# A change to a kernel

A Trainium2 kernel in raw Bass. Each change is traced through the code before it is run; then its result is given, and at the end why.

## The inputs

From the reference program:

~~~python
kernel_name = 'mk_gnn_preln_d1_gnn_r32_4bff94'
_drawn_inputs = setup_inputs
def setup_inputs(seed: int=0):
    np.random.seed(seed)
    _w = jnp.asarray
    def _rec_inputs():
        import jax
        import jax.numpy as jnp
        _gk = jax.random.key(seed)
        x = -1.686e-05 + 1 * jax.random.normal(jax.random.fold_in(_gk, 1), (3125, 160), jnp.float32)
        _s = jax.random.randint(jax.random.fold_in(_gk, 2), (25000,), 0, 3125, jnp.int32)
        _d = jax.random.randint(jax.random.fold_in(_gk, 3), (25000,), 0, 3125, jnp.int32)
        _loop = jnp.arange(3125, dtype=jnp.int32)
        src = jnp.concatenate([_s, _d, _loop])
        dst = jnp.concatenate([_d, _s, _loop])
        _o = jnp.argsort(dst, stable=True)
        src = src[_o]
        dst = dst[_o]
        edge_attr_4 = -0.000107899 + 1.00008 * jax.random.normal(jax.random.fold_in(_gk, 11), (53125, 4), jnp.float32)
        edge_attr_8 = jax.random.uniform(jax.random.fold_in(_gk, 12), (53125, 8), jnp.float32, 0.0, 1)
        return (x, src, dst, edge_attr_4, edge_attr_8)
    x, src, dst, edge_attr_4, edge_attr_8 = _rec_inputs()
    def _L0_gnn_setup():
        import jax, jax.numpy as jnp
        import numpy as np
        N = 50000
        E = 25000
        MUL0 = 64
        MUL1 = 32
        NB = 8
        HID = 64
        WNUM = MUL0 + MUL0 + MUL1 + MUL1
        D_IN = MUL0 + 3 * MUL1
        AVG_DEG = E / N
        key = jax.random.key(seed)
        ks = jax.random.split(key, 16)
        p = lambda i, s: jax.random.normal(ks[i], s, jnp.float32)
        return {'node_features': p(0, (N, D_IN)), 'edge_sh': p(1, (E, 4)), 'edge_embed': jax.random.uniform(ks[2], (E, NB), jnp.float32), 'W1_s': p(3, (MUL0, MUL0)), 'W1_v': p(4, (MUL1, MUL1)), 'fc_w1': p(5, (NB, HID)), 'fc_b1': jnp.zeros((HID,), jnp.float32), 'fc_w2': p(6, (HID, WNUM)) * 0.1, 'fc_b2': jnp.zeros((WNUM,), jnp.float32), 'W2_s': p(7, (96, 96)), 'W2_v': p(8, (96, MUL1)), 'Wsc_s': p(9, (MUL0, 96)), 'Wsc_v': p(10, (MUL1, MUL1)), 'edge_index': jax.random.randint(ks[11], (2, E), 0, N)}
    _L0_gnn_all = _L0_gnn_setup()
    _L0_gnn_in = {k: v for k, v in _L0_gnn_all.items() if k in ('W1_s', 'W1_v', 'fc_w1', 'fc_b1', 'fc_w2', 'fc_b2', 'W2_s', 'W2_v', 'Wsc_s', 'Wsc_v')}
    del _L0_gnn_all
    return {'x': x, 'src': src, 'dst': dst, 'edge_attr_4': edge_attr_4, 'edge_attr_8': edge_attr_8, 'L0_gnn_W1_s': _L0_gnn_in['W1_s'], 'L0_gnn_W1_v': _L0_gnn_in['W1_v'], 'L0_gnn_fc_w1': _L0_gnn_in['fc_w1'], 'L0_gnn_fc_b1': _L0_gnn_in['fc_b1'], 'L0_gnn_fc_w2': _L0_gnn_in['fc_w2'], 'L0_gnn_fc_b2': _L0_gnn_in['fc_b2'], 'L0_gnn_W2_s': _L0_gnn_in['W2_s'], 'L0_gnn_W2_v': _L0_gnn_in['W2_v'], 'L0_gnn_Wsc_s': _L0_gnn_in['Wsc_s'], 'L0_gnn_Wsc_v': _L0_gnn_in['Wsc_v']}
def setup_inputs(seed=0):
    import zlib
    import numpy as np
    out = dict(_drawn_inputs(seed))
    spreads = {'L0_gnn_fc_b1': (0.0, 0.1), 'L0_gnn_fc_b2': (0.0, 0.1)}
    factors = {}
    for name, (base, spread) in spreads.items():
        noise = np.random.default_rng([zlib.crc32(name.encode()), seed]).standard_normal(out[name].shape)
        drawn = base * np.exp(spread * noise) if base else spread * noise
        out[name] = jnp.asarray(drawn.astype(out[name].dtype))
    for name, factor in factors.items():
        out[name] = (out[name] * factor).astype(out[name].dtype)
    return out
~~~

## The kernel

This version passes the check below. Parts that the changes do not touch are left out, as marked.

~~~python
from contextlib import ExitStack
import concourse.bass as bass
from concourse import mybir
F32 = mybir.dt.float32
I32 = mybir.dt.int32
ALU = mybir.AluOpType
ACT = mybir.ActivationFunctionType
AX = mybir.AxisListType
N = 3125
E = 53125
D = 160
S0, V0, NC = 64, 32, 3
VD = V0 * NC
NB, HID, WN = 8, 64, 192
TE = 128
QT = 4
NQ = -(-E // (TE * QT))
NT = NQ * QT
EP = NT * TE
SLOTS = 4
NI = NQ // SLOTS
WIN = 12
AC = 4
NTN = 125
NN = N // NTN
WIDE = 112
G = 5
# ... lines 28 to 34 stand in the diff
RAW_FROM = 2
NR = NI - RAW_FROM
RG = 6
HEAD_RAW = 2
assert NR % RG == 0
NS, ROWS = 4, 11
SLOW_FROM = NI - NS
assert NI * SLOTS == NQ and NN * NTN == N and NG * G == NN and NI - LEAD == NN - 2
def build(nc, x, src_t, src_q, dst_t, dst_q, sh_t, emb_t, w1s, w1v, fc1, fb1, fc2, fb2, w2s, w2v, wscs, wscv, out):
    ctx = ExitStack()
    with ctx:
        def sb(name, shape, dt=F32):
            return ctx.enter_context(nc.sbuf_tensor(name, shape, dt))
        def sem(name):
            return ctx.enter_context(nc.semaphore(name))
        x_flat = sb("x_sb", [NTN, NN * D])
        z_flat = sb("z_sb", [NTN, NN * D])
        hT_flat = sb("hT", [VD, NN * 2 * NTN])
        x_sb = x_flat.rearrange("p (t d) -> p t d", d=D)
        z_sb = z_flat.rearrange("p (t d) -> p t d", d=D)
        hT = hT_flat.rearrange("p (t a n) -> p t a n", a=2, n=NTN)
        wo_v = sb("wo_v", [VD, V0])
        wo_s = sb("wo_s", [128, 96])
        w_s = sb("w_s", [VD, S0 + 96])
        w_own = sb("w_own", [VD, NC, V0])
        fc1_sb = sb("fc1_sb", [128, 2 * HID])
        emb = sb("emb", [128, SLOTS, 2 * TE])
        fb1_sb = sb("fb1_sb", [2 * HID, 1])
        fc2_sb = sb("fc2_sb", [2 * HID, 2, WN])
        fb2_sb = sb("fb2_sb", [128, WN])
        hid = sb("hid", [128, 2, 2, TE])
        src_sb = sb("src_sb", [128, NT], I32)
        dstrel = sb("dstrel", [128, NT + QT])
        sh_sb = sb("sh_sb", [128, NT + QT, 4])
        iota = sb("iota", [128, WIN])
        M = sb("M", [128, QT, WIN])
        S = sb("S", [128, 2, QT, WIN, 4])
        base = sb("base", [1, NT])
        base_i = sb("base_i", [1, NT], I32)
        widest_i = sb("widest_i", [1, 1], I32)
        agg = sb("agg", [128, (N + WIN) * AC])
        ps = ctx.enter_context(nc.psum_tensor("ps", [128, 8, 512], F32))
        ident = sb("ident", [128, 128])
        w_tab = sb("w_tab", [VD, 128])
        eps = sb("eps", [128, 1])
        slow = sb("slow", [128, NS, D])
        slow_i = sb("slow_i", [1, NS * TE], I32)
        raw_flat = sb("raw", [128, NR * D])
        raw = raw_flat.rearrange("p (r d) -> p r d", d=D)
        raw_stats = sb("raw_stats", [128, NR, 6])
        raw_mv = sb("raw_mv", [128, NR, 2])
        raw_mean = sb("raw_mean", [128, NR])
        raw_rstd = sb("raw_rstd", [128, NR])
        table = nc.dram_tensor("table", [N, D], F32, kind="Internal").ap()
        agg_v = agg[:, 0:N * AC].rearrange("p (n c) -> p n c", c=AC)
        xv = x.rearrange("(t p) d -> p t d", p=NTN)
        tablev = table.rearrange("(t p) d -> p t d", p=NTN)
        def vec(ap):
            return ap.rearrange("p (m c) -> p c m", c=NC)
        tmp = ctx.enter_context(ExitStack())
# ... lines 95 to 101 stand in the diff
        meanvar = sbt("meanvar", [NTN, NN, 2])
        rstd = sbt("rstd", [NTN, NN])
        nmr = sbt("nmr", [NTN, NN])
        w_v_in = sbt("w_v_in", [VD, 2, V0])
        own_c = sbt("own_c", [VD, NC])
        dst_sb = sbt("dst_sb", [128, NT], I32)
        ones = sbt("ones", [NQ, 128])
        diag = sbt("diag", [NQ, NQ, QT])
        dq = sbt("dq", [NQ, QT, TE], I32)
        dmin = sbt("dmin", [NQ, QT])
        dmax = sbt("dmax", [NQ, QT])
        spread = sbt("spread", [NQ, QT])
        qrow = sbt("qrow", [NQ, 1])
        early = sbt("early", [NQ, QT])
        most = sbt("most", [NQ, 1])
        widest = sbt("widest", [1, 1])
        s_x = [sem(f"s_x{g}") for g in range(NG)]
# ... lines 119 to 126 stand in the diff
            sem("s_" + n) for n in ("prod", "sb", "tabw", "own", "scaled", "dve"))
        s_mm, s_minb, s_row, s_base, s_spread, s_ones = (
            sem("s_" + n) for n in ("mm", "minb", "row", "base", "spread", "ones"))
        node_loads = [
            (w_s[0:S0, 0:S0], w1s), (w_s[0:S0, S0:], wscs),
# ... lines 132 to 134 left out
        other_loads = [
# ... lines 136 to 140 left out
        stores = [(0, 6, 3), (6, 12, 6), (12, 18, 9), (18, 22, 11), (22, NN, 13)]
        TABLE_IN = 32 * len(stores)
        def hT_ps(t):
            return ps[0:VD, t % 4, 0:2 * NTN].rearrange("p (a n) -> p a n", a=2)
        def prod_ps(t):
            return ps[0:NTN, 4 + (t // 2) % 3, 256 * (t % 2):256 * (t % 2) + S0 + 128]
# ... lines 147 to 381 stand in the diff
        hr = sb("hr", [128, D])
        hrT = sb("hrT", [VD, 2, TE])
        aggT = sb("aggT", [128, AC, NTN])
        hTt = sb("hTt", [VD, 2, NTN])
        gates = [sb(f"gates{k}", [NTN, V0]) for k in range(3)]
        xh = [sb(f"xh{k}", [NTN, D]) for k in range(3)]
        res = [sb(f"res{k}", [NTN, D]) for k in range(3)]
        p_emb = [sem(f"p_emb{u}") for u in range(SLOTS)]
        p_gath = [sem(f"p_gath{u}") for u in range(SLOTS)]
        p_last = [sem(f"p_last{j}") for j in range(QT)]
        p_slow = [sem(f"p_slow{m}") for m in range(NS)]
        p_hidps, p_hid, p_w, p_prod, p_S, p_out, p_agg, p_win = (
            sem("p_" + n) for n in ("hidps", "hid", "w", "prod", "S", "out", "agg", "win"))
        p_rstat, p_rmv, p_rstd, p_rinv, p_rsub, p_rh = (
            sem("p_" + n) for n in ("rstat", "rmv", "rstd", "rinv", "rsub", "rh"))
        p_prime, p_seed, p_M = (sem("p_" + n) for n in ("prime", "seed", "M"))
        n_cols, n_ps, n_act, n_xh, n_gate, n_res, n_out = (
            sem("n_" + n) for n in ("cols", "ps", "act", "xh", "gate", "res", "out"))
# ... lines 400 to 413 left out
        def out_ps(q):
            bank = 0 if isinstance(q, int) and q == NQ - 2 else 6
            return ps[:, bank, 0:QT * WIN * AC].rearrange("p (j n c) -> p j n c", j=QT, c=AC)
        def last_ps(j):
            lo = WIN * AC * (j % 2) * (j < 2)
            return ps[:, (2, 2, 3, 6)[j], lo:lo + WIN * AC].rearrange("p (n c) -> p n c", c=AC)
# ... lines 420 to 431 stand in the diff
                            sp.wait_ge(p_hidps, q - SLOTS + 1)
                        sp.dma_start(emb[0:2 * NB, u, :], emb_t[:, bass.ds(q * 2 * TE, 2 * TE)]).then_inc(p_emb[u], 16)
                    def store(t):
                        sp.wait_ge(n_res, t + 1)
                        sp.dma_start(out[bass.ds(t * NTN, NTN), :], res[of(t)][:, :]).then_inc(n_out, 16)
                    def indices(n0):
                        n1 = min(n0 + ROWS, NS * TE)
                        return nc.values_load_multi_w_load_instructions(
                            slow_i[0:1, n0:n1], engines=[mybir.EngineType.SP], min_val=0, max_val=N - 1,
                            skip_runtime_bounds_check_because="src lies in [0, N)")[1]
                    def rows(n0, idx):
                        for k, r in enumerate(idx):
                            m, p = (n0 + k) // TE, (n0 + k) % TE
                            sp.dma_start(slow[p:p + 1, m, :], table[bass.ds(r, 1), :]).then_inc(p_slow[m], 16)
                    for i in range(NI):
                        for u in range(SLOTS):
                            step(i, u)
                            if i == 1 and u == 0:
                                sp.wait_ge(s_slow, 16 * NS)
                                sp.wait_ge(s_tabw, TABLE_IN)
# ... lines 452 to 459 left out
                                store(i - LEAD - 1)
                    store(NN - 3)
                    store(NN - 2)
                    sp.wait_ge(n_res, NN)
                    sp.dma_start(out[N - NTN:N - NTN + WIDE, :], res[2][0:WIDE, :]).then_inc(n_out, 16)
# ... lines 465 to 470 stand in the diff
                        if q >= SLOTS:
                            pool.wait_ge(p_prod, q - SLOTS + 1)
                            pool.wait_ge(p_w, q - 1)
                        raw_tile = u == SLOTS - 1 and q // SLOTS >= RAW_FROM
                        slow_tile = u == 1 and q // SLOTS >= SLOW_FROM
                        for j in range(QT - raw_tile - slow_tile):
                            t = q * QT + j
                            arrived = p_gath[u] if q < NQ - 1 else p_last[j]
                            nc.gpsimd.indirect_dma_start(
                                gath[:, u, j, :], None, table,
                                bass.IndirectOffsetOnAxis(ap=src_sb[:, t:t + 1], axis=0)).then_inc(arrived, 16)
                    for u in range(SLOTS):
                        pool.wait_ge(p_gath[u], landed(NI - 1 - u // (SLOTS - 1), u))
                    for j in range(QT - 1):
# ... lines 485 to 490 stand in the diff
                            act.wait_ge(n_ps, t)
                        nc.scalar.copy(aggT[:, :, :], agg[:, bass.ds(t * (NTN * AC), NTN * AC)].rearrange(
                            "p (n c) -> p c n", c=AC))
                        nc.scalar.copy(hTt.rearrange("p a n -> p (a n)"),
                                       hT_flat[:, bass.ds(t * (2 * NTN), 2 * NTN)]).then_inc(n_cols, 1)
                    def node_tile(t):
# ... lines 497 to 501 left out
                        nc.scalar.activation(res[k][:, 0:S0], o_ps[k][:, 0:S0], ACT.Silu).then_inc(n_act, 1)
# ... lines 503 to 530 left out
                    def raw_std(g):
                        act.wait_ge(p_rmv, g - HEAD_RAW + 1)
                        sl = slice(g * RG, g * RG + RG)
                        nc.scalar.activation(raw_rstd[:, sl], raw_mv[:, sl, 1], ACT.Sqrt,
                                             bias=eps[:, 0:1]).then_inc(p_rstd, 1)
# ... lines 536 to 547 left out
                    node_columns(NN - 2, (NQ - 2) * QT)
                    node_tile(NN - 2)
                    node_tile(NN - 1)
                    act.wait_ge(n_res, NN)
# ... lines 552 to 557 stand in the diff
                    dve.wait_ge(p_win, 1)
                    nc.vector.tensor_scalar_mul(base_i[:, :], base[:, :], float(AC)).then_inc(p_win, 1)
                    dve.wait_ge(p_win, 2)
                    def matches(q):
# ... lines 562 to 567 left out
                    def selectors(q, u):
                        dve.wait_ge(p_M, q + 1)
                        nc.vector.tensor_tensor(
                            S[:, u % 2, :, :, :], M[:, :, :].unsqueeze(3).broadcast_to([128, QT, WIN, 4]),
                            sh_sb[:, bass.ds(q * QT, QT), :].unsqueeze(2).broadcast_to([128, QT, WIN, 4]),
                            ALU.mult).then_inc(p_S, 1)
                    def products(i, q, u):
                        dve.wait_ge(p_gath[u], landed(i, u))
                        dve.wait_ge(p_w, q + 1)
                        w, g, pu = w_ps(u), gath[:, u, :, :], P[:, u % 2, :, :]
                        nc.vector.tensor_tensor(pu[:, :, 0:128].rearrange("p j (a m) -> p j a m", a=2),
                                                w[:, :, 0:128].rearrange("p j (a m) -> p j a m", a=2),
                                                g[:, :, 0:S0].unsqueeze(2).broadcast_to([128, QT, 2, S0]), ALU.mult)
                        for a in range(2):
                            lo = 128 + V0 * a
                            ins = nc.vector.tensor_tensor(
                                pu[:, :, 128:PC].rearrange("p j (c a m) -> p j c a m", c=NC, a=2)[:, :, :, a, :],
                                w[:, :, lo:lo + V0].unsqueeze(2).broadcast_to([128, QT, NC, V0]),
                                g[:, :, S0:D].rearrange("p j (c m) -> p j c m", c=NC), ALU.mult)
                        ins.then_inc(p_prod, 1)
# ... lines 588 to 638 left out
                    def raw_moments(g):
                        dve.wait_ge(s_raw[g], 16 * RG)
                        for r in range(g * RG, g * RG + RG):
                            nc.vector.bn_stats(raw_stats[:, r, :], raw[:, r, :]).then_inc(p_rstat, 1)
                        dve.wait_ge(p_rstat, (g - HEAD_RAW + 1) * RG)
                        for r in range(g * RG, g * RG + RG):
                            ins = nc.vector.bn_aggr(raw_mv[:, r, :], raw_stats[:, r, :])
                        ins.then_inc(p_rmv, 1)
                    def raw_scale(g):
                        sl = slice(g * RG, g * RG + RG)
                        dve.wait_ge(p_rstd, g - HEAD_RAW + 1)
                        nc.vector.reciprocal(raw_rstd[:, sl], raw_rstd[:, sl])
                        nc.vector.tensor_copy(raw_mean[:, sl], raw_mv[:, sl, 0]).then_inc(p_rinv, 1)
                        dve.wait_ge(p_rinv, g - HEAD_RAW + 1)
# ... lines 653 to 710 left out
                    with dve.Fori(LEAD + 1, SLOW_FROM) as i:
                        for u in range(SLOTS):
                            step(i, u, i - LEAD)
                    for i in range(SLOW_FROM, NI):
                        for u in range(SLOTS):
                            step(i, u, i - LEAD)
# ... lines 717 to 722 stand in the diff
                    def hidden(i, q, u):
                        with_raw = not (isinstance(i, int) and i < RAW_FROM)
                        if with_raw and u == 1:
                            pe.wait_ge(p_rh, i - RAW_FROM + 1)
# ... lines 727 to 729 left out
                        ins = nc.tensor.matmul(hid_ps, fc1_sb[:, :], emb[:, u, :], start=True, stop=True)
                        if with_raw and u == 1:
                            nc.tensor.transpose(rawT_ps[0:S0, 0, :], hr[:, 0:S0], ident[:, :])
                            ins = nc.tensor.transpose(rawT_ps[:, 1, :], hr[:, S0:D], ident[:, :])
                        if with_raw and u == 2:
                            nc.tensor.matmul(raw_ps[:, 0:S0], hrT[0:S0, 0, :], w_s[0:S0, 0:S0], start=True, stop=True)
                            ins = nc.tensor.matmul(raw_ps[:, S0:D], hrT[:, 1, :], w_tab[:, 0:VD], start=True, stop=True)
                        ins.then_inc(p_hidps, 1)
# ... lines 738 to 813 left out
                    pe.wait_ge(p_agg, NT)
                    sums_part(o_ps[2], [agg_v[:, N - NTN:N, k] for k in range(AC)])
            nums = [s.num for s in pass_sems]
            assert max(nums) - min(nums) + 1 == len(nums)
# ... lines 818 to 825 stand in the diff
    from concourse.bass_utils import run_bass_kernel_spmd as run
    a = {k: np.asarray(v) for k, v in inputs.items()}
    pad = EP - E
    src = np.pad(a["src"], (0, pad), mode="edge")
    dst = np.pad(a["dst"], (0, pad), mode="edge")
    sh = np.pad(a["edge_attr_4"], ((0, pad + QT * TE), (0, 0)))
    emb = np.pad(a["edge_attr_8"], ((0, pad), (0, 0))).reshape(NQ, 2, 2, TE, NB).transpose(2, 4, 0, 1, 3)
    emb = emb.reshape(2 * NB, NQ * 2 * TE)
# ... lines 834 to 855 left out
~~~

## The check

Each version is built for the chip and then run in the instruction-level simulator with its race detector on. The run must end, and the outputs must be finite and agree with the reference within bounds. A version can fail by a data race, a semaphore race, a deadlock, NaN or inf, wrong values, a read of memory that it has not written, or a refusal by the build. The simulator fills memory that was never written with NaN and refuses most reads of bytes that still belong to an earlier tile. The race detector takes semaphore waits and drains, with what follows from them, as order. Queue order serves between TensorE's matmuls and transposes, except in the row-tile case below; on another engine it does not order a compute instruction's write after an earlier compute instruction's read, whatever the distance. It also counts as data races, when nothing orders them, two engines on one PSUM bank and 32-partition quadrant, reads included; two matmuls from different row tiles of one tiling mode into one bank and quadrant; and two Pool instructions in which different Q7 cores both read or both write the same 16 partitions, the cores being counted from each operand's start partition. A wait on an engine's compute instruction covers its earlier compute instructions. Most reads of SBUF or PSUM bytes last written under another tensor's name are refused, padding included.

## Change 1, to the kernel above

~~~diff
--- before.py
+++ after.py
@@ -28,7 +28,7 @@
 NG = NN // G
 LEAD = 3
 EPS = 1e-5
-ZEROS, ZERO_DMA = 2048, 8192
+DVE_CLEAR = 8192
 WARM_NODES = 17
 MINB_AT = 20
 PC = 320
@@ -95,7 +95,6 @@
         def sbt(name, shape, dt=F32):
             return tmp.enter_context(nc.sbuf_tensor(name, shape, dt))
         zero = sbt("zero", [128, 1])
-        zeros = sbt("zeros", [128, ZEROS])
         root = sbt("root", [NTN, 1])
         prod = sbt("prod", [NTN, NN, D])
         stats = sbt("stats", [NTN, NN, 6])
@@ -119,8 +118,8 @@
         s_raw = [sem(f"s_raw{g}") for g in range(NR // RG)]
         s_slow, s_src, s_rstat, s_rmv, s_rstd2, s_rinv = (sem("s_" + n) for n in ("slow", "src", "rstat", "rmv", "rstd2", "rinv"))
         s_idx, s_dq, s_wn, s_wo, s_oz = (sem("s_" + n) for n in ("idx", "dq", "wn", "wo", "oz"))
-        s_pz, s_ident, s_iota, s_agg, s_zero, s_clear, s_cact = (
-            sem("s_" + n) for n in ("pz", "ident", "iota", "agg", "zero", "clear", "cact"))
+        s_pz, s_ident, s_iota, s_zero, s_cact, s_clear = (
+            sem("s_" + n) for n in ("pz", "ident", "iota", "zero", "cact", "clear"))
         s_stat, s_std, s_rstd, s_z, s_hT, s_hTsb = (sem("s_" + n) for n in ("stat", "std", "rstd", "z", "hT", "hTsb"))
         s_tstat = sem("s_tstat")
         s_prod, s_sb, s_tabw, s_own, s_scaled, s_dve = (
@@ -147,235 +146,223 @@
         minb_ps, most_ps = ps[:, 7, 0:NT], ps[0:1, 3, 0:NQ]
         def pair_ps(k):
             return ps[0:NTN, 4 + k % 3, :].rearrange("p (t d) -> p t d", d=256)[:, :, 0:D]
-        with nc.Block() as block:
-            @block.sync
-            def _(sp):
-                sp.dma_start(src_sb[:, :], src_t).then_inc(s_src, 16)
-                for g in range(NG):
-                    for lo, hi in ((0, WIDE), (WIDE, NTN)):
-                        sp.dma_start(x_sb[lo:hi, g * G:g * G + G, :], xv[lo:hi, g * G:g * G + G, :]).then_inc(s_x[g], 16)
-                sp.dma_start(dq[:, :, :], dst_q).then_inc(s_dq, 16)
-                sp.dma_start(dst_sb[:, :], dst_t).then_inc(s_idx, 16)
-                for m in range(NS):
-                    t = (SLOW_FROM + m) * SLOTS * QT + 2 * QT - 1
-                    sp.dma_start(slow_i[:, m * TE:m * TE + TE], src_q[t:t + 1, :]).then_inc(s_slow, 16)
-                sp.dma_start(sh_sb[:, :, :], sh_t).then_inc(s_idx, 16)
-                sp.wait_ge(s_agg, 1)
-                for lo in range(0, ZERO_DMA, ZEROS):
-                    sp.dma_start(agg[:, lo:lo + ZEROS], zeros[:, :]).then_inc(s_clear, 16)
-                sp.wait_ge(s_oz, 1)
-                for dst, w in other_loads:
-                    sp.dma_start(dst, w).then_inc(s_wo, 16)
-                for t0, t1, pairs in stores:
-                    sp.wait_ge(s_sb, pairs)
-                    for lo, hi in ((0, WIDE), (WIDE, NTN)):
-                        sp.dma_start(tablev[lo:hi, t0:t1, :], prod[lo:hi, t0:t1, :]).then_inc(s_tabw, 16)
-            @block.gpsimd
-            def _(pool):
-                nc.gpsimd.memset(ident[:, :], 0.0).then_inc(s_ident, 1)
-                pool.wait_ge(s_ident, 1)
-                nc.gpsimd.affine_select(out=ident[:, :], in_=ident[:, :], compare_op=ALU.not_equal, fill=1.0, base=0,
-                                        pattern=[[-1, 128]], channel_multiplier=1).then_inc(s_ident, 1)
-                nc.gpsimd.iota(qrow[:, :], pattern=[[0, 1]], base=0, channel_multiplier=NTN,
-                               allow_small_or_imprecise_dtypes=True).then_inc(s_iota, 1)
-                nc.gpsimd.memset(fc1_sb[:, :], 0.0)
-                nc.gpsimd.memset(fc2_sb[:, :, :], 0.0)
-                nc.gpsimd.memset(wo_s[:, :], 0.0).then_inc(s_oz, 1)
-                nc.gpsimd.memset(dstrel[:, NT:], 0.0)
-                nc.gpsimd.iota(iota[:, :], pattern=[[1, WIN]], base=0, channel_multiplier=0,
-                               allow_small_or_imprecise_dtypes=True).then_inc(s_iota, 1)
-                nc.gpsimd.memset(zeros[:, :], 0.0).then_inc(s_agg, 1)
-                pool.wait_ge(s_src, 16)
-                for r in range(NR):
-                    t = (RAW_FROM + r) * SLOTS * QT + SLOTS * QT - 1
-                    nc.gpsimd.indirect_dma_start(
-                        raw[:, r, :], None, x,
-                        bass.IndirectOffsetOnAxis(ap=src_sb[:, t:t + 1], axis=0)).then_inc(s_raw[r // RG], 16)
-                pool.wait_ge(s_iota, 2)
-                pool.wait_ge(s_agg, 1)
-                pool.wait_ge(s_clear, 16 * (ZERO_DMA // ZEROS))
-            @block.scalar
-            def _(act):
-                for dst, w in node_loads:
-                    act.dma_start(dst, w).then_inc(s_wn, 16)
-                act.wait_ge(s_zero, 2)
-                nc.scalar.activation(root[:, :], eps[0:NTN, :], ACT.Sqrt)
-                nc.scalar.copy(emb[:, :, :], zero[:, 0:1].unsqueeze(2).broadcast_to([128, SLOTS, 2 * TE]))
-                act.wait_ge(s_own, 2)
-                act.wait_ge(s_wn, 16 * len(node_loads))
-                nc.scalar.activation(w_s[0:S0, :], w_s[0:S0, :], ACT.Copy, scale=S0 ** -0.5)
-                for comp in range(NC):
-                    ins = nc.scalar.activation(w_tab[:, V0 * comp:V0 * (comp + 1)], w_v_in[:, 0, :], ACT.Copy,
-                                               scale=own_c[:, comp:comp + 1])
-                ins.then_inc(s_scaled, 1)
-                def h_columns(t):
-                    act.wait_ge(s_hT, t + 1)
-                    nc.scalar.activation(hT[:, t, :, :], hT_ps(t), ACT.Relu).then_inc(s_hTsb, 1)
-                def products(k):
-                    t1 = min(2 * k + 2, NN)
-                    act.wait_ge(s_prod, t1)
-                    nc.scalar.copy(prod[:, 2 * k:t1, :], pair_ps(k)[:, 0:t1 - 2 * k, :]).then_inc(s_sb, 1)
-                def clear(lo, hi):
-                    nc.scalar.copy(agg[:, lo:hi], zero[:, 0:1].broadcast_to([128, hi - lo])).then_inc(s_cact, 1)
-                def std(g):
-                    act.wait_ge(s_stat, g + 1)
-                    sl = slice(g * G, g * G + G)
-                    nc.scalar.activation(rstd[:, sl], meanvar[:, sl, 1], ACT.Sqrt, bias=eps[0:NTN, 0:1]).then_inc(s_std, 1)
-                def raw_std(g):
-                    act.wait_ge(s_rmv, g + 1)
-                    sl = slice(g * RG, g * RG + RG)
-                    nc.scalar.activation(raw_rstd[:, sl], raw_mv[:, sl, 1], ACT.Sqrt, bias=eps[:, 0:1]).then_inc(s_rstd2, 1)
-                std(0)
-                for t in range(NN):
-                    h_columns(t)
-                    if t % G == 2 and t // G + 1 < NG:
-                        std(t // G + 1)
-                    if t % 2 == 1 and t >= 3:
-                        products((t - 3) // 2)
-                for k in range((NN - 3) // 2, (NN + 1) // 2):
-                    products(k)
-                clear(ZERO_DMA, (N + WIN) * AC)
-                for g in range(HEAD_RAW):
-                    raw_std(g)
-                act.wait_ge(s_cact, 1)
-            @block.vector
-            def _(dve):
-                chain = [0]
-                def link(ins):
-                    chain[0] += 1
-                    ins.then_inc(s_dve, 1)
-                    dve.wait_ge(s_dve, chain[0])
-                def tile_stats(g):
-                    dve.wait_ge(s_x[g], 32)
-                    for t in range(g * G, g * G + G):
-                        nc.vector.bn_stats(stats[:, t, :], x_sb[:, t, :]).then_inc(s_tstat, 1)
-                def mean_and_variance(g):
-                    dve.wait_ge(s_tstat, g * G + G)
-                    for t in range(g * G, g * G + G):
-                        ins = nc.vector.bn_aggr(meanvar[:, t, :], stats[:, t, :])
-                    ins.then_inc(s_stat, 1)
-                def scale_and_bias(g):
-                    sl = slice(g * G, g * G + G)
-                    dve.wait_ge(s_std, g + 1)
-                    link(nc.vector.reciprocal(rstd[:, sl], rstd[:, sl]))
-                    nc.vector.scalar_tensor_tensor(nmr[:, sl], meanvar[:, sl, 0], -1.0, rstd[:, sl],
-                                                   ALU.mult, ALU.mult).then_inc(s_rstd, 1)
-                    dve.wait_ge(s_rstd, g + 1)
-                def normalised(g):
-                    for t in range(g * G, g * G + G):
-                        nc.vector.tensor_scalar(z_sb[:, t, :], x_sb[:, t, :], rstd[:, t:t + 1], nmr[:, t:t + 1],
-                                                ALU.mult, ALU.add).then_inc(s_z, 1)
-                def minima():
-                    dve.wait_ge(s_dq, 16)
-                    dve.wait_ge(s_iota, 1)
-                    nc.vector.tensor_reduce(dmax[:, :], dq[:, :, :], AX.X, ALU.max)
-                    link(nc.vector.tensor_reduce(dmin[:, :], dq[:, :, :], AX.X, ALU.min))
-                    link(nc.vector.scalar_tensor_tensor(early[:, :], dmin[:, :], -float(SLOTS),
-                                                        qrow[:, :].broadcast_to([NQ, QT]), ALU.mult, ALU.add))
-                    nc.vector.tensor_tensor(spread[:, :], dmax[:, :], dmin[:, :], ALU.subtract)
-                    link(nc.vector.tensor_scalar(early[:, :], early[:, :], float(NTN * (SLOTS * (LEAD - 1) - 2)), float(WIN),
-                                                 ALU.is_gt, ALU.mult))
-                    link(nc.vector.tensor_tensor(spread[:, :], spread[:, :], early[:, :], ALU.add))
-                    nc.vector.tensor_tensor(diag[:, :, :], dmin[:, :].unsqueeze(1).broadcast_to([NQ, NQ, QT]),
-                                            ident[0:NQ, 0:NQ].unsqueeze(2).broadcast_to([NQ, NQ, QT]), ALU.mult)
-                    nc.vector.tensor_reduce(most[:, :], spread[:, :], AX.X, ALU.max).then_inc(s_mm, 1)
-                def output_weights():
-                    dve.wait_ge(s_wo, 16 * len(other_loads))
-                    dve.wait_ge(s_wn, 16 * len(node_loads))
-                    nc.vector.tensor_tensor(w_own[:, :, :], w_v_in[:, 1, :].unsqueeze(1).broadcast_to([VD, NC, V0]),
-                                            own_c[:, :].unsqueeze(2).broadcast_to([VD, NC, V0]), ALU.mult)
-                    for ap, k in ((wo_v[:, :], c), (wo_s[0:96, :], c), (wo_s[96:128, :], c * 3.0 ** -0.5)):
-                        nc.vector.tensor_scalar_mul(ap, ap, k)
-                def raw_moments(g):
-                    dve.wait_ge(s_raw[g], 16 * RG)
-                    for r in range(g * RG, g * RG + RG):
-                        nc.vector.bn_stats(raw_stats[:, r, :], raw[:, r, :]).then_inc(s_rstat, 1)
-                    dve.wait_ge(s_rstat, g * RG + RG)
-                    for r in range(g * RG, g * RG + RG):
-                        ins = nc.vector.bn_aggr(raw_mv[:, r, :], raw_stats[:, r, :])
-                    ins.then_inc(s_rmv, 1)
-                def raw_scale(g):
-                    sl = slice(g * RG, g * RG + RG)
-                    dve.wait_ge(s_rstd2, g + 1)
-                    nc.vector.reciprocal(raw_rstd[:, sl], raw_rstd[:, sl])
-                    nc.vector.tensor_copy(raw_mean[:, sl], raw_mv[:, sl, 0]).then_inc(s_rinv, 1)
-                def windows():
-                    dve.wait_ge(s_idx, 32)
-                    dve.wait_ge(s_minb, 1)
-                    nc.vector.scalar_tensor_tensor(dstrel[:, 0:NT], dst_sb[:, :], float(WIN), minb_ps,
-                                                   ALU.add, ALU.subtract)
-                    nc.vector.tensor_scalar_add(base[:, :], minb_ps[0:1, :], -float(WIN)).then_inc(s_base, 1)
-                def passes_needed():
-                    dve.wait_ge(s_row, 1)
-                    link(nc.vector.tensor_reduce(widest[:, :], most_ps, AX.X, ALU.max))
-                    nc.vector.tensor_scalar_add(widest_i[:, :], widest[:, :], 1.0).then_inc(s_spread, 1)
-                    dve.wait_ge(s_base, 1)
-                    dve.wait_ge(s_spread, 1)
-                nc.vector.memset(zero[:, :], 0.0).then_inc(s_zero, 1)
-                nc.vector.memset(eps[:, :], EPS).then_inc(s_zero, 1)
-                nc.vector.memset(ps[64:96, 0:4, 0:2 * NTN], 0.0)
-                nc.vector.memset(ps[64:96, 0, 2 * TE:3 * TE], 0.0).then_inc(s_pz, 1)
-                nc.vector.memset(ones[:, :], 1.0).then_inc(s_ones, 1)
-                nc.vector.memset(w_s[S0:VD, :], 0.0)
-                b, c = V0 ** -0.5, (2.0 / 96.0) ** 0.5
-                nc.vector.memset(w_tab[:, V0 * NC:], 0.0).then_inc(s_own, 1)
-                dve.wait_ge(s_ident, 2)
-                link(nc.vector.tensor_reduce(own_c[:, :], ident[0:VD, 0:VD].rearrange("p (m c) -> p c m", c=NC),
-                                             AX.X, ALU.add))
-                nc.vector.tensor_scalar_mul(own_c[:, :], own_c[:, :], b).then_inc(s_own, 1)
-                tile_stats(0)
-                mean_and_variance(0)
-                scale_and_bias(0)
-                normalised(0)
-                tile_stats(1)
-                mean_and_variance(1)
-                for g in range(1, NG):
-                    if g + 1 < NG:
-                        tile_stats(g + 1)
-                    scale_and_bias(g)
-                    normalised(g)
-                    if g + 1 < NG:
-                        mean_and_variance(g + 1)
-                    if g == 1:
-                        minima()
-                raw_moments(0)
-                windows()
-                raw_moments(1)
-                passes_needed()
-                output_weights()
-                for g in range(HEAD_RAW):
-                    raw_scale(g)
-                dve.wait_ge(s_rinv, HEAD_RAW)
-            @block.tensor
-            def _(pe):
-                pe.wait_ge(s_ident, 2)
-                for _ in range(WARM_NODES):
-                    nc.tensor.matmul(ps[:, 7, 0:128], ident[:, :], ident[:, :], start=True, stop=True)
-                pe.wait_ge(s_pz, 1)
-                for t in range(NN + 2):
-                    if t < NN:
-                        pe.wait_ge(s_z, t + 1)
-                        if t >= 4:
-                            pe.wait_ge(s_hTsb, t - 3)
-                        nc.tensor.transpose(hT_ps(t)[0:S0, 0, :], z_sb[:, t, 0:S0], ident[0:NTN, 0:NTN])
-                        nc.tensor.transpose(hT_ps(t)[:, 1, :], z_sb[:, t, S0:D],
-                                            ident[0:NTN, 0:NTN]).then_inc(s_hT, 1)
-                    if t == MINB_AT:
-                        pe.wait_ge(s_ones, 1)
-                        pe.wait_ge(s_mm, 1)
-                        nc.tensor.matmul(minb_ps, ones[:, :], diag.rearrange("p q t -> p (q t)"),
-                                         start=True, stop=True).then_inc(s_minb, 1)
-                    if t >= 2:
-                        u = t - 2
-                        if u == 0:
-                            pe.wait_ge(s_scaled, 1)
-                        pe.wait_ge(s_hTsb, u + 1)
-                        if u >= 6:
-                            pe.wait_ge(s_sb, u // 2 - 2)
-                        nc.tensor.matmul(prod_ps(u)[:, 0:128], hT[:, u, 0, :], w_s[:, 0:128], start=True, stop=True)
-                        nc.tensor.matmul(prod_ps(u)[:, S0:S0 + 128], hT[:, u, 1, :], w_tab[:, :],
-                                         start=True, stop=True).then_inc(s_prod, 1)
-                nc.tensor.transpose(most_ps, most[:, :], ident[0:NQ, 0:NQ]).then_inc(s_row, 1)
+        def node_sp(sp):
+            sp.dma_start(src_sb[:, :], src_t).then_inc(s_src, 16)
+            for g in range(NG):
+                for lo, hi in ((0, WIDE), (WIDE, NTN)):
+                    sp.dma_start(x_sb[lo:hi, g * G:g * G + G, :], xv[lo:hi, g * G:g * G + G, :]).then_inc(s_x[g], 16)
+            sp.dma_start(dq[:, :, :], dst_q).then_inc(s_dq, 16)
+            sp.dma_start(dst_sb[:, :], dst_t).then_inc(s_idx, 16)
+            for m in range(NS):
+                t = (SLOW_FROM + m) * SLOTS * QT + 2 * QT - 1
+                sp.dma_start(slow_i[:, m * TE:m * TE + TE], src_q[t:t + 1, :]).then_inc(s_slow, 16)
+            sp.dma_start(sh_sb[:, :, :], sh_t).then_inc(s_idx, 16)
+            sp.wait_ge(s_oz, 1)
+            for dst, w in other_loads:
+                sp.dma_start(dst, w).then_inc(s_wo, 16)
+            for t0, t1, pairs in stores:
+                sp.wait_ge(s_sb, pairs)
+                for lo, hi in ((0, WIDE), (WIDE, NTN)):
+                    sp.dma_start(tablev[lo:hi, t0:t1, :], prod[lo:hi, t0:t1, :]).then_inc(s_tabw, 16)
+        def node_pool(pool):
+            nc.gpsimd.memset(ident[:, :], 0.0).then_inc(s_ident, 1)
+            pool.wait_ge(s_ident, 1)
+            nc.gpsimd.affine_select(out=ident[:, :], in_=ident[:, :], compare_op=ALU.not_equal, fill=1.0, base=0,
+                                    pattern=[[-1, 128]], channel_multiplier=1).then_inc(s_ident, 1)
+            nc.gpsimd.iota(qrow[:, :], pattern=[[0, 1]], base=0, channel_multiplier=NTN,
+                           allow_small_or_imprecise_dtypes=True).then_inc(s_iota, 1)
+            nc.gpsimd.memset(fc1_sb[:, :], 0.0)
+            nc.gpsimd.memset(fc2_sb[:, :, :], 0.0)
+            nc.gpsimd.memset(wo_s[:, :], 0.0).then_inc(s_oz, 1)
+            nc.gpsimd.memset(dstrel[:, NT:], 0.0)
+            nc.gpsimd.iota(iota[:, :], pattern=[[1, WIN]], base=0, channel_multiplier=0,
+                           allow_small_or_imprecise_dtypes=True).then_inc(s_iota, 1)
+            pool.wait_ge(s_src, 16)
+            for r in range(NR):
+                t = (RAW_FROM + r) * SLOTS * QT + SLOTS * QT - 1
+                nc.gpsimd.indirect_dma_start(
+                    raw[:, r, :], None, x,
+                    bass.IndirectOffsetOnAxis(ap=src_sb[:, t:t + 1], axis=0)).then_inc(s_raw[r // RG], 16)
+        def node_act(act):
+            for dst, w in node_loads:
+                act.dma_start(dst, w).then_inc(s_wn, 16)
+            act.wait_ge(s_zero, 2)
+            nc.scalar.activation(root[:, :], eps[0:NTN, :], ACT.Sqrt)
+            nc.scalar.copy(emb[:, :, :], zero[:, 0:1].unsqueeze(2).broadcast_to([128, SLOTS, 2 * TE]))
+            act.wait_ge(s_own, 2)
+            act.wait_ge(s_wn, 16 * len(node_loads))
+            nc.scalar.activation(w_s[0:S0, :], w_s[0:S0, :], ACT.Copy, scale=S0 ** -0.5)
+            for comp in range(NC):
+                ins = nc.scalar.activation(w_tab[:, V0 * comp:V0 * (comp + 1)], w_v_in[:, 0, :], ACT.Copy,
+                                           scale=own_c[:, comp:comp + 1])
+            ins.then_inc(s_scaled, 1)
+            def h_columns(t):
+                act.wait_ge(s_hT, t + 1)
+                nc.scalar.activation(hT[:, t, :, :], hT_ps(t), ACT.Relu).then_inc(s_hTsb, 1)
+            def products(k):
+                t1 = min(2 * k + 2, NN)
+                act.wait_ge(s_prod, t1)
+                nc.scalar.copy(prod[:, 2 * k:t1, :], pair_ps(k)[:, 0:t1 - 2 * k, :]).then_inc(s_sb, 1)
+            def clear(lo, hi):
+                nc.scalar.copy(agg[:, lo:hi], zero[:, 0:1].broadcast_to([128, hi - lo])).then_inc(s_cact, 1)
+            def std(g):
+                act.wait_ge(s_stat, g + 1)
+                sl = slice(g * G, g * G + G)
+                nc.scalar.activation(rstd[:, sl], meanvar[:, sl, 1], ACT.Sqrt, bias=eps[0:NTN, 0:1]).then_inc(s_std, 1)
+            def raw_std(g):
+                act.wait_ge(s_rmv, g + 1)
+                sl = slice(g * RG, g * RG + RG)
+                nc.scalar.activation(raw_rstd[:, sl], raw_mv[:, sl, 1], ACT.Sqrt, bias=eps[:, 0:1]).then_inc(s_rstd2, 1)
+            std(0)
+            for t in range(NN):
+                h_columns(t)
+                if t % G == 2 and t // G + 1 < NG:
+                    std(t // G + 1)
+                if t % 2 == 1 and t >= 3:
+                    products((t - 3) // 2)
+            for k in range((NN - 3) // 2, (NN + 1) // 2):
+                products(k)
+            for g in range(HEAD_RAW):
+                raw_std(g)
+            clear(DVE_CLEAR, (N + WIN) * AC)
+        def node_dve(dve):
+            chain = [0]
+            def link(ins):
+                chain[0] += 1
+                ins.then_inc(s_dve, 1)
+                dve.wait_ge(s_dve, chain[0])
+            def tile_stats(g):
+                dve.wait_ge(s_x[g], 32)
+                for t in range(g * G, g * G + G):
+                    nc.vector.bn_stats(stats[:, t, :], x_sb[:, t, :]).then_inc(s_tstat, 1)
+            def mean_and_variance(g):
+                dve.wait_ge(s_tstat, g * G + G)
+                for t in range(g * G, g * G + G):
+                    ins = nc.vector.bn_aggr(meanvar[:, t, :], stats[:, t, :])
+                ins.then_inc(s_stat, 1)
+            def scale_and_bias(g):
+                sl = slice(g * G, g * G + G)
+                dve.wait_ge(s_std, g + 1)
+                link(nc.vector.reciprocal(rstd[:, sl], rstd[:, sl]))
+                nc.vector.scalar_tensor_tensor(nmr[:, sl], meanvar[:, sl, 0], -1.0, rstd[:, sl],
+                                               ALU.mult, ALU.mult).then_inc(s_rstd, 1)
+                dve.wait_ge(s_rstd, g + 1)
+            def normalised(g):
+                for t in range(g * G, g * G + G):
+                    nc.vector.tensor_scalar(z_sb[:, t, :], x_sb[:, t, :], rstd[:, t:t + 1], nmr[:, t:t + 1],
+                                            ALU.mult, ALU.add).then_inc(s_z, 1)
+            def minima():
+                dve.wait_ge(s_dq, 16)
+                dve.wait_ge(s_iota, 1)
+                nc.vector.tensor_reduce(dmax[:, :], dq[:, :, :], AX.X, ALU.max)
+                link(nc.vector.tensor_reduce(dmin[:, :], dq[:, :, :], AX.X, ALU.min))
+                link(nc.vector.scalar_tensor_tensor(early[:, :], dmin[:, :], -float(SLOTS),
+                                                    qrow[:, :].broadcast_to([NQ, QT]), ALU.mult, ALU.add))
+                nc.vector.tensor_tensor(spread[:, :], dmax[:, :], dmin[:, :], ALU.subtract)
+                link(nc.vector.tensor_scalar(early[:, :], early[:, :], float(NTN * (SLOTS * (LEAD - 1) - 2)), float(WIN),
+                                             ALU.is_gt, ALU.mult))
+                link(nc.vector.tensor_tensor(spread[:, :], spread[:, :], early[:, :], ALU.add))
+                nc.vector.tensor_tensor(diag[:, :, :], dmin[:, :].unsqueeze(1).broadcast_to([NQ, NQ, QT]),
+                                        ident[0:NQ, 0:NQ].unsqueeze(2).broadcast_to([NQ, NQ, QT]), ALU.mult)
+                nc.vector.tensor_reduce(most[:, :], spread[:, :], AX.X, ALU.max).then_inc(s_mm, 1)
+            def output_weights():
+                dve.wait_ge(s_wo, 16 * len(other_loads))
+                dve.wait_ge(s_wn, 16 * len(node_loads))
+                nc.vector.tensor_tensor(w_own[:, :, :], w_v_in[:, 1, :].unsqueeze(1).broadcast_to([VD, NC, V0]),
+                                        own_c[:, :].unsqueeze(2).broadcast_to([VD, NC, V0]), ALU.mult)
+                for ap, k in ((wo_v[:, :], c), (wo_s[0:96, :], c), (wo_s[96:128, :], c * 3.0 ** -0.5)):
+                    nc.vector.tensor_scalar_mul(ap, ap, k)
+            def raw_moments(g):
+                dve.wait_ge(s_raw[g], 16 * RG)
+                for r in range(g * RG, g * RG + RG):
+                    nc.vector.bn_stats(raw_stats[:, r, :], raw[:, r, :]).then_inc(s_rstat, 1)
+                dve.wait_ge(s_rstat, g * RG + RG)
+                for r in range(g * RG, g * RG + RG):
+                    ins = nc.vector.bn_aggr(raw_mv[:, r, :], raw_stats[:, r, :])
+                ins.then_inc(s_rmv, 1)
+            def raw_scale(g):
+                sl = slice(g * RG, g * RG + RG)
+                dve.wait_ge(s_rstd2, g + 1)
+                nc.vector.reciprocal(raw_rstd[:, sl], raw_rstd[:, sl])
+                nc.vector.tensor_copy(raw_mean[:, sl], raw_mv[:, sl, 0]).then_inc(s_rinv, 1)
+            def windows():
+                dve.wait_ge(s_idx, 32)
+                dve.wait_ge(s_minb, 1)
+                nc.vector.scalar_tensor_tensor(dstrel[:, 0:NT], dst_sb[:, :], float(WIN), minb_ps,
+                                               ALU.add, ALU.subtract)
+                nc.vector.tensor_scalar_add(base[:, :], minb_ps[0:1, :], -float(WIN)).then_inc(s_base, 1)
+            def passes_needed():
+                dve.wait_ge(s_row, 1)
+                link(nc.vector.tensor_reduce(widest[:, :], most_ps, AX.X, ALU.max))
+                nc.vector.tensor_scalar_add(widest_i[:, :], widest[:, :], 1.0).then_inc(s_spread, 1)
+                dve.wait_ge(s_base, 1)
+                dve.wait_ge(s_spread, 1)
+            nc.vector.memset(zero[:, :], 0.0).then_inc(s_zero, 1)
+            nc.vector.memset(eps[:, :], EPS).then_inc(s_zero, 1)
+            nc.vector.memset(ps[64:96, 0:4, 0:2 * NTN], 0.0)
+            nc.vector.memset(ps[64:96, 0, 2 * TE:3 * TE], 0.0).then_inc(s_pz, 1)
+            nc.vector.memset(ones[:, :], 1.0).then_inc(s_ones, 1)
+            nc.vector.memset(w_s[S0:VD, :], 0.0)
+            b, c = V0 ** -0.5, (2.0 / 96.0) ** 0.5
+            nc.vector.memset(w_tab[:, V0 * NC:], 0.0).then_inc(s_own, 1)
+            dve.wait_ge(s_ident, 2)
+            link(nc.vector.tensor_reduce(own_c[:, :], ident[0:VD, 0:VD].rearrange("p (m c) -> p c m", c=NC),
+                                         AX.X, ALU.add))
+            nc.vector.tensor_scalar_mul(own_c[:, :], own_c[:, :], b).then_inc(s_own, 1)
+            tile_stats(0)
+            mean_and_variance(0)
+            scale_and_bias(0)
+            normalised(0)
+            tile_stats(1)
+            mean_and_variance(1)
+            for g in range(1, NG):
+                if g + 1 < NG:
+                    tile_stats(g + 1)
+                scale_and_bias(g)
+                normalised(g)
+                if g + 1 < NG:
+                    mean_and_variance(g + 1)
+                if g == 1:
+                    minima()
+            raw_moments(0)
+            windows()
+            raw_moments(1)
+            passes_needed()
+            output_weights()
+            for g in range(HEAD_RAW):
+                raw_scale(g)
+            nc.vector.memset(agg[:, 0:DVE_CLEAR], 0.0).then_inc(s_clear, 1)
+            dve.wait_ge(s_rinv, HEAD_RAW)
+            dve.wait_ge(s_clear, 1)
+        def node_pe(pe):
+            pe.wait_ge(s_ident, 2)
+            for _ in range(WARM_NODES):
+                nc.tensor.matmul(ps[:, 7, 0:128], ident[:, :], ident[:, :], start=True, stop=True)
+            pe.wait_ge(s_pz, 1)
+            for t in range(NN + 2):
+                if t < NN:
+                    pe.wait_ge(s_z, t + 1)
+                    if t >= 4:
+                        pe.wait_ge(s_hTsb, t - 3)
+                    nc.tensor.transpose(hT_ps(t)[0:S0, 0, :], z_sb[:, t, 0:S0], ident[0:NTN, 0:NTN])
+                    nc.tensor.transpose(hT_ps(t)[:, 1, :], z_sb[:, t, S0:D],
+                                        ident[0:NTN, 0:NTN]).then_inc(s_hT, 1)
+                if t == MINB_AT:
+                    pe.wait_ge(s_ones, 1)
+                    pe.wait_ge(s_mm, 1)
+                    nc.tensor.matmul(minb_ps, ones[:, :], diag.rearrange("p q t -> p (q t)"),
+                                     start=True, stop=True).then_inc(s_minb, 1)
+                if t >= 2:
+                    u = t - 2
+                    if u == 0:
+                        pe.wait_ge(s_scaled, 1)
+                    pe.wait_ge(s_hTsb, u + 1)
+                    if u >= 6:
+                        pe.wait_ge(s_sb, u // 2 - 2)
+                    nc.tensor.matmul(prod_ps(u)[:, 0:128], hT[:, u, 0, :], w_s[:, 0:128], start=True, stop=True)
+                    nc.tensor.matmul(prod_ps(u)[:, S0:S0 + 128], hT[:, u, 1, :], w_tab[:, :],
+                                     start=True, stop=True).then_inc(s_prod, 1)
+            nc.tensor.transpose(most_ps, most[:, :], ident[0:NQ, 0:NQ]).then_inc(s_row, 1)
         tmp.close()
         gath = sb("gath", [128, SLOTS, QT, D])
         P = sb("P", [128, 2, QT, PC])
@@ -420,12 +407,15 @@
         o_ps = [ps[0:NTN, 7, 0:WN], ps[0:NTN, 7, 0:WN], ps[0:NTN, 1, 0:WN]]
         def of(t):
             return 0 if not isinstance(t, int) or t < NN - 2 else t - (NN - 3)
-        end = nc.values_load(widest_i[0:1, 0:1], min_val=1, max_val=N + WIN,
-                             skip_runtime_bounds_check_because="dst lies in [0, N)")
-        def passes():
+        def load_end():
+            return nc.values_load(widest_i[0:1, 0:1], min_val=1, max_val=N + WIN,
+                                  skip_runtime_bounds_check_because="dst lies in [0, N)")
+        def passes(first):
             with nc.Block() as block:
                 @block.sync
                 def _(sp):
+                    if first:
+                        node_sp(sp)
                     def step(i, u):
                         q = i * SLOTS + u
                         if not (isinstance(i, int) and i == 0):
@@ -465,6 +455,8 @@
                     sp.wait_ge(n_out, 16 * NN + 16)
                 @block.gpsimd
                 def _(pool):
+                    if first:
+                        node_pool(pool)
                     pool.wait_ge(s_tabw, TABLE_IN)
                     for q in range(NQ):
                         u = q % SLOTS
@@ -485,6 +477,9 @@
                         pool.wait_ge(p_last[j], 16)
                 @block.scalar
                 def _(act):
+                    if first:
+                        node_act(act)
+                        act.wait_ge(s_wo, 16 * len(other_loads))
                     def node_columns(t, added):
                         act.wait_ge(p_agg, added)
                         if not (isinstance(t, int) and t == 0):
@@ -552,6 +547,10 @@
                     act.dma_start(out[N - NTN + WIDE:N, :], res[2][WIDE:NTN, :]).then_inc(n_out, 16)
                 @block.vector
                 def _(dve):
+                    if first:
+                        node_dve(dve)
+                        dve.wait_ge(s_iota, 2)
+                        dve.wait_ge(s_cact, 1)
                     nc.vector.tensor_scalar_add(dstrel[:, 0:NT], dstrel[:, 0:NT], -float(WIN))
                     nc.vector.tensor_scalar(base[:, :], base[:, :], float(WIN), float(N - 1),
                                             ALU.add, ALU.min).then_inc(p_win, 1)
@@ -717,6 +716,14 @@
                     dve.wait_ge(p_agg, NT)
                 @block.tensor
                 def _(pe):
+                    if first:
+                        node_pe(pe)
+                    if first:
+                        pe.wait_ge(s_hTsb, NN)
+                        pe.wait_ge(s_sb, (NN + 1) // 2)
+                        pe.wait_ge(s_base, 1)
+                        pe.wait_ge(s_spread, 1)
+                        pe.wait_ge(s_wo, 16 * len(other_loads))
                     def prime(bank):
                         nc.tensor.matmul(ps[:, bank, 0:256 + WN], x_flat[:, 0:128], x_flat[:, 0:256 + WN],
                                          start=True, stop=True).then_inc(p_prime, 1)
@@ -818,8 +825,9 @@
             nc.gpsimd.dma_reset(range(min(nums), max(nums) + 1))
             nc.gpsimd.sem_clear(range(min(nums), max(nums) + 1))
             nc.all_engine_barrier()
-        with nc.Fori(0, end, WIN):
-            passes()
+        passes(True)
+        with nc.Fori(WIN, load_end(), WIN):
+            passes(False)
 def kernel(**inputs):
     import numpy as np
     import concourse.bacc as bacc
~~~

### Trace

1. The diff, hunk by hunk.
- Constants: `ZEROS, ZERO_DMA` become `DVE_CLEAR = 8192`.
- `zeros` (8192 bytes per partition) goes. `s_agg` goes and `s_clear` changes owner.
- The first `nc.Block()` is dissolved into `node_sp`, `node_pool`, `node_act`, `node_dve` and `node_pe`. The agg-clearing DMAs go, and DVE memsets `agg[:, 0:8192]`. ACT's `clear(...)` moves behind the two `raw_std` calls, and its closing `act.wait_ge(s_cact, 1)` goes. Pool loses its closing waits.
- `end` becomes `load_end()`, called after the first pass.
- `passes(first)` prefixes each engine with its node part, with extra waits on ACT (`s_wo`), DVE (`s_iota`, `s_cact`) and PE (`s_hTsb`, `s_sb`, `s_base`, `s_spread`, `s_wo`).
- `passes(True)` runs once, then `Fori(WIN, load_end(), WIN)`.

2. Sizes. NQ = ceil(53125/512) = 104, NT = 416, NI = 26, NN = 25. `agg` holds (3125+12)*4 = 12548 columns. DVE clears 0..8191 and ACT clears 8192..12547, so cover is complete and disjoint. Both are ordered before the DVE pass work by `dve.wait_ge(s_clear, 1)` and `dve.wait_ge(s_cact, 1)`.

3. What did the old block end provide? All engines finished before any pass began. `tmp.close()` still comes before `gath`, `P`, `hr` and the rest are allocated, so these take the bytes of `zero`, `root`, `prod` and so on. Now the temporaries live in the same block as their successors, so each overlap needs a semaphore.
Offsets from the start of the freed region, ignoring padding: `zero` 0..4, `root` 4..8, `prod` 8..16008 (25*160*4 = 16000), `stats` to 16608, `meanvar` to 16808, `rstd` to 16908, `nmr` to 17008, `w_v_in` to 17264, `own_c` to 17276, `dst_sb` to 18940, `ones` to 19452, `diag` to 21116, `dq` to 23164.
New tensors: `gath` 4*4*160*4 = 10240 bytes, 0..10240. `P` 2*4*320*4 = 10240 bytes, to 20480. `hr` to 21120, `hrT` to 22144, `aggT` to 24144.

4. `gath` over `prod`. Is the table store's read of `prod` finished before a gather writes? Pool has `pool.wait_ge(s_tabw, TABLE_IN)`, with TABLE_IN = 32*5 = 160. That is all ten store DMAs at 16 each, so the full count proves that they have landed. The last store waits `s_sb` 13, which ACT's last `products(12)` posts. ACT's writes of `prod` are therefore also ordered.

5. `gath` over `zero`. Who still reads `zero`? ACT runs `products(11)`, `products(12)`, then `raw_std(0)`, `raw_std(1)`, then `clear(DVE_CLEAR, (N + WIN) * AC)`, whose source is `zero[:, 0:1].broadcast_to([128, hi - lo])`, 4356 elements long.
Pool's first gather, q = 0, u = 0, j = 0, writes `gath[:, 0, 0, :]`, bytes 0..640 of every partition, which includes the bytes of `zero`. Since `zero` is the first temporary and `gath` the first tensor after the close, the overlap does not depend on padding.
What does Pool wait for? Its own `s_ident`, then `s_src`, then `s_tabw`. For q < SLOTS the `if q >= SLOTS` waits are skipped, and nothing else is printed before the gather. The chain behind `s_tabw` reaches ACT only up to the increment of `s_sb` to 13, which comes before the clear in ACT's stream. The increment that follows the clear is `s_cact`, and its only waiter is DVE.

6. Could another path order it? `raw_std(1)` waits for `s_rmv` 2 from DVE, which only delays the clear further. No Pool or SP wait before the gather depends on DVE's `s_cact` wait. SP's stores need `s_sb` only. So the read of `zero` by the clear and the gather's write are unordered on every schedule. In the old code the end of the block stood between them.
The consequence on a late clear would be node features copied into `agg`, or a read of bytes now owned by `gath`. The race exists even if the clear happens to come first. This is a firm finding.

7. `P` and `hr` over the small temporaries. `own_c` and `w_v_in` are read by DVE in `output_weights` and by ACT before `s_scaled`. PE waits `s_scaled`, and DVE's first `P` write comes behind `p_gath`, which follows `s_tabw` and hence the ACT products. DVE's own reads are covered by `dve.wait_ge(s_clear, 1)`, a wait on a later DVE instruction. `ones` and `diag` are read by PE's minima matmul, and DVE waited on `s_minb`. `most` is read by the PE transpose, and DVE waited on `s_row`. These hold.

8. PSUM at the seam. `prime` writes banks that ACT and DVE have used. PE waits `s_hTsb` 25, `s_sb` 13, `s_base` for the bank 7 reads by DVE, and `s_spread` for `most_ps` in bank 3. DVE's memsets into banks 0..3 lie before `s_pz`. All closed. `x_flat` as prime operand was loaded under `s_x`, which DVE waited for before `s_z`, which PE waited for.

9. `emb`. SP's first-trip `emb` loads have no wait of their own, but SP has passed `wait_ge(s_sb, 13)`, which is behind ACT's zeroing copy of `emb`. Closed. Weights on ACT are gated by `s_wo`, and the `fc1_sb`/`fc2_sb` memsets precede `s_oz`. Several ACT, DVE and PE lines of the pass are left out; the finding does not need them.

10. Loop count. The first pass stands for offset 0, and the loop starts at WIN with the `widest_i` value, loaded after `passes(True)` has ended. No deadlock is visible: every new wait has its producer in another engine's node part, or, for `s_clear`, earlier in DVE's own.

11. Weighing. One certain fault stands: ACT's `clear` reads `zero` while Pool's gather writes the same bytes as `gath`, with no semaphore between. A stale-name read would need the gather to win, which is less likely because the stores take microseconds to confirm. The forecast is a data race.

Verdict before the run: it fails with a data race (chance of passing: 6 in 100).

### Result

The version read memory that it had not written, or went out of bounds.

~~~text
RuntimeError: Attempt to read data for sbuf tensor zero (id: 39) accessed memory that's potentially conflicting with
  - gath (line 47, 
~~~

## Trying a fix

Step 5 found this fault. The refused tensor `zero` is the source of ACT's `clear`; the named conflict, `gath`, is the gather's destination, and the message stops after its `line 47`. Giving `zero` storage that survives `tmp.close()` cures it without an added wait.

~~~diff
--- before.py
+++ after.py
@@ -78,4 +78,5 @@
         w_tab = sb("w_tab", [VD, 128])
         eps = sb("eps", [128, 1])
+        zero = sb("zero", [128, 1])
         slow = sb("slow", [128, NS, D])
         slow_i = sb("slow_i", [1, NS * TE], I32)
@@ -95,5 +96,4 @@
         def sbt(name, shape, dt=F32):
             return tmp.enter_context(nc.sbuf_tensor(name, shape, dt))
-        zero = sbt("zero", [128, 1])
         root = sbt("root", [NTN, 1])
         prod = sbt("prod", [NTN, NN, D])
~~~

With `zero` allocated beside `eps`, no later tensor takes its bytes, so the late `clear` is harmless. `gath` then covers only `root` and `prod`, both finished behind `s_tabw`. One padded word per partition is small beside the space left. The temporaries shift slightly, but DVE's waits cover their readers before `P` and `hr` are written. A hidden race in the left-out pass lines at the seam is the main remaining risk. Chance of passing: 77 in 100.

The patched version passed the check.

The pass confirms that a `zero` outside the freed region ends the refusal, and nothing else is reported; the patched version was not run on a chip. It cures the fault: no later tensor shares the bytes, and no wait is added, so gathers may still overlap the clear. It gives up one padded word per partition. The printed lines show no other temporary that needs the same move; the left-out lines of the pass were not traced.

## Why change 1 failed

A temporary's bytes may pass to a new tensor only after its last use, read or write, has finished, ordered before the new owner's first write. The rule comes from the check; the missing order comes from the code. In the passing kernel the block's end, behind `act.wait_ge(s_cact, 1)`, separated the two. The message does not name the reading instruction, but the only other printed reader of `zero`, ACT's copy into `emb`, stands before the products whose `s_sb` the table stores wait for, so only the `clear` can meet the gather. A chip could be harmed too: if a gather lands before the clear reads, a gathered `table` value is copied into `agg` columns 8192 to 12547.

The trace in hindsight. Steps 5 and 6 found the pair and the missing wait. The slip is in step 11: "A stale-name read would need the gather to win, which is less likely because the stores take microseconds to confirm." That weighed only the store side. Step 6 itself had noted that `raw_std(1)` holds the clear back until `s_rmv` 2. That increment comes from DVE's `raw_moments(1)`, which stands after `raw_moments(0)` and `windows()`, and `windows()` waits for `s_minb` and `s_idx`. Neither side was timed, so the race could not be ranked above the ownership refusal. The stated check also refuses a read of bytes last written under another tensor's name, and the two buffers have different names, so that refusal deserved at least equal weight.

The unpadded sizes recount correctly: `prod` ends at 16008, `gath` at 10240, `diag` at 21116, `aggT` at 24144. The pass of the patched version showed no second fault.

To carry over. When a block boundary between freed temporaries and the tensors that reuse their bytes is removed, find the last use of each temporary on every engine, read or write, and an order from it to the first write of the new owner. Where there is none, add one or keep the temporary out of the freed storage. In a forecast, when no order exists and the names differ, weigh a stale-owner refusal by tracing the waits on both sides before calling it a race.
